# A change to a kernel

A Trainium2 kernel in raw Bass. Each change is traced through the code before it is run; then its result is given, and at the end why.

## The inputs

From the reference program:

~~~python
kernel_name = 'mk_adaln_d1_jaxref_r8_1c12f7'
~~~

The reference program's inputs, by name, type and shape:

~~~text
L0_attn_hidden_states: float32 [4, 512, 256]
L0_attn_Wq: float32 [2048, 256]
L0_attn_bq: float32 [2048]
L0_attn_Wk: float32 [2048, 256]
L0_attn_bk: float32 [2048]
L0_attn_Wv: float32 [2048, 256]
L0_attn_bv: float32 [2048]
L0_attn_Wo: float32 [256, 2048]
L0_attn_bo: float32 [256]
L0_ffn_W_fc: float32 [1024, 256]
L0_ffn_W_proj: float32 [256, 1024]
L0_c: float32 [4, 256]
L0_wmod: float32 [256, 1536]
~~~

## The kernel

This version passes the check below. Parts that the changes do not touch are left out, as marked.

~~~python
from contextlib import ExitStack
import numpy as np
import concourse.bass as bass
from concourse import mybir
F32 = mybir.dt.float32
F16 = mybir.dt.float16
BF16 = mybir.dt.bfloat16
ALU = mybir.AluOpType
ACT = mybir.ActivationFunctionType
AX_X = mybir.AxisListType.X
P = 128
B, S, D, H, HD, F = 4, 512, 256, 16, 128, 1024
INNER = H * HD
DC = D // P
FC = F // P
QT = S // P
J = 4
QUADS = H // J
GROUP = 64
HID = 3
NG = 2 * F * D // P // GROUP
W_SCALE = 16.0
WO_SCALE = 64.0
P_SCALE = 1024.0
CTX_UNSCALE = 1.0 / P_SCALE
OUT_UNSCALE = 1.0 / (W_SCALE * WO_SCALE)
LN_EPS = 1e-5
RMS_EPS = float(np.finfo(np.float32).eps)
MASKED = -1e30
SA, CA, GA, SB, CB, GB = range(6)
S_OFF = {3: 0, 2: 512, 0: 896, 1: 1024}
S_COLS = 1280
S_BANKS = [(3,), (2, 0), (1,)]
T_OFF = {0: 0, 1: 512, 3: 896, 2: 1024}
T_USES = [(0,), (1, 3), (2,)]
T_WIDTH = [512, 512, 256]
def adaln_block(nc, xT, wqkvT, bqkv, woT, bvT, bo, wfc, wproj, cT, wmod, rope, out):
    with ExitStack() as ctx:
        def sb(name, shape, dt):
            return ctx.enter_context(nc.sbuf_tensor(name, shape, dt))
        def sem(name):
            return ctx.enter_context(nc.semaphore(name))
        w_split = sb("w_split", [P, 2, 3, DC, INNER], F16)
# ... lines 44 to 49 left out
        stage_w = arena[:, 0:3072].rearrange("p (m c n) -> p m c n", m=3, c=DC)
# ... lines 51 to 68 left out
        wmod_sb = residual[:, :, :, :].rearrange("p k c n -> p (k c n)").rearrange("p (c n) -> p c n", c=DC)
# ... lines 70 to 88 left out
        c_sb = sb("c_sb", [P, DC * B], F32)
# ... lines 90 to 92 left out
        c_silu = sb("c_silu", [P, DC, B], F32)
        mod = sb("mod", [P, 6, DC, B], F32)
# ... lines 95 to 102 left out
        t_scale = sb("t_scale", [P, NG], BF16)
        t_thr = sb("t_thr", [P, NG], F32)
        def pbank(name, shape=(P, 512), dt=F32):
            return ctx.enter_context(nc.psum_tensor(name, list(shape), dt))
        qk_bank = [pbank("q_bank"), pbank("k_bank")]
        s_bank = pbank("s_bank", (P, 3, 512))
        s_flat = s_bank[:, :, :].rearrange("p a n -> p (a n)")
        t_bank = [pbank("t_bank0"), pbank("t_bank1")]
        ctx_bank = pbank("ctx_bank")
        x_loaded, c_loaded, wmod_loaded, rope_loaded, bias_loaded = map(
            sem, ("x_loaded", "c_loaded", "wmod_loaded", "rope_loaded", "bias_loaded"))
        w_loaded, wo_loaded, tern_loaded, xres_loaded, out_stored = map(
            sem, ("w_loaded", "wo_loaded", "tern_loaded", "xres_loaded", "out_stored"))
        consts, w_hi, w_lo, wo_hi, wo_lo, bias_scaled = map(
            sem, ("consts", "w_hi", "w_lo", "wo_hi", "wo_lo", "bias_scaled"))
        c_exped, silu_step, mod_psum, mod_ready, gate_step, bo_psum, gates_ready = map(
            sem, ("c_exped", "silu_step", "mod_psum", "mod_ready", "gate_step", "bo_psum", "gates_ready"))
        tern_step, tern_parts, tern_signed = map(sem, ("tern_step", "tern_parts", "tern_signed"))
        t_full, t_free = sem("t_full"), sem("t_free")
        q_psum, k_psum, q_swap, k_swap, q_cos, k_cos = map(
            sem, ("q_psum", "k_psum", "q_swap", "k_swap", "q_cos", "k_cos"))
        rope_sin, rope_done, qk_hi, q_lo, k_lo = map(sem, ("rope_sin", "rope_done", "qk_hi", "q_lo", "k_lo"))
# ... lines 125 to 135 left out
        LN_USES = 2
        TURNS = 4
        MS_USES = 2
        QUAD_USES = 3 * J + QT
        FIRST_USES = LN_USES + TURNS + QT
        LOOP_BASE = LN_USES + FIRST_USES + 2 * (QUAD_USES + LN_USES)
        BATCH_USES = QUADS * QUAD_USES + LN_USES + FC + MS_USES
        class Uses:
            def __init__(self, base):
                self.base, self.n = base, 0
            def next(self):
                self.n += 1
                return self.base + (self.n - 1), t_bank[(self.n - 1) % 2]
        class Norm:
            def __init__(self, L, b, x, to, shift, scale, slots=slots_b):
                self.L, self.b, self.x, self.to, self.shift, self.scale = L, b, x, to, shift, scale
                self.d, self.sq, self.sum, self.rs = slots[:, 0:2], slots[:, 2:4], slots[:, 4], slots[:, 5]
        def first_norm(b):
            return Norm(b, b, x_in, h_split[:, :, :, b * S:(b + 1) * S], SA, CA,
                        slots_b if b < 2 else residual[:, :, :, :].rearrange("p k c n -> p (k c) n"))
        def second_norm(b):
            return Norm(b + B, b, x_mid, h2_split, SB, CB)
        def schedule(eng, quad, out_product, norm_step, ffn):
            for q in range(3):
                quad(q, 0, q * J, q * J - J, Uses(LN_USES + (q > 0) * (FIRST_USES + (q - 1) * (QUAD_USES + LN_USES))),
                     norm=first_norm(q + 1), first=q == 0)
            with eng.Fori(0, B - 1) as b:
                u = b * BATCH_USES + LOOP_BASE
                g = b * QUADS + QUADS
                quad(g - 1, b, 3 * J, 2 * J, Uses(u))
                quad(g, b + 1, 0, H - J, Uses(u + QUAD_USES))
                out_product(b)
                quad(g + 1, b + 1, J, 0, Uses(u + 2 * QUAD_USES), norm=second_norm(b))
                ffn(b, Uses(u + (3 * QUAD_USES + LN_USES)))
                quad(g + 2, b + 1, 2 * J, J, Uses(u + (3 * QUAD_USES + LN_USES + FC + MS_USES)))
            b, g = B - 1, B * QUADS
            u = b * BATCH_USES + LOOP_BASE
            quad(g - 1, b, 3 * J, 2 * J, Uses(u))
            quad(g, B, 0, H - J, Uses(u + QUAD_USES), drain=True)
            out_product(b)
            uses = Uses(u + QUAD_USES + 3 * J)
            for step in range(J):
                norm_step(step, second_norm(b), uses)
            ffn(b, uses)
        def column(i):
            return slice(i, i + 1) if isinstance(i, int) else bass.ds(i, 1)
        def runs(first, drain, j):
            return not drain, not (first and j == 0) and not (drain and j > 0), \
                (not first or j >= 2) and not (drain and j >= 2), \
                (not first or j >= 3) and not (drain and j >= 3), not first
        @block.sync
        def _(sp):
            def load_x(b):
                if b > 0:
                    sp.wait_ge(ln_squared, DC * b)
                    sp.wait_ge(ln_summed, b)
                sp.dma_start(x_in[:, :, :], xT[:, :, b * S:(b + 1) * S].rearrange("c p n -> p c n")).then_inc(x_loaded, 16)
            def load_w(q):
                if q > 0:
                    sp.wait_ge(w_hi, 3 * q)
                    sp.wait_ge(w_lo, 3 * q)
                for m in range(3):
                    sp.dma_start(stage_w[:, m], wqkvT[m, :, :, q * 512:(q + 1) * 512].rearrange("c p n -> p c n"))\
                        .then_inc(w_loaded, 16)
            load_x(0)
            sp.dma_start(c_sb[:, :], cT).then_inc(c_loaded, 16)
            sp.dma_start(bias_raw[:, :, :], bqkv).then_inc(bias_loaded, 16)
            sp.dma_start(bias_v[:, :], bvT).then_inc(bias_loaded, 16)
            sp.dma_start(bias_o[:, :], bo).then_inc(bias_loaded, 16)
            sp.dma_start(wmod_sb, wmod.rearrange("c p n -> p c n")).then_inc(wmod_loaded, 16)
            load_w(0)
            sp.dma_start(cos_sin[:, :, :], rope).then_inc(rope_loaded, 16)
            sp.dma_start(stage_t[:, 0:NG // 2].rearrange("p (c g) n -> p c g n", c=FC), wfc.rearrange("(c p) (g n) -> p c g n", p=P, n=GROUP)).then_inc(tern_loaded, 16)
            sp.dma_start(stage_t[:, NG // 2:NG].rearrange("p (c g) n -> p c g n", c=DC), wproj.rearrange("(c p) (g n) -> p c g n", p=P, n=GROUP)).then_inc(tern_loaded, 16)
            load_x(1)
            for q in range(1, QUADS):
                load_w(q)
            sp.wait_ge(w_hi, 3 * QUADS)
            sp.wait_ge(w_lo, 3 * QUADS)
            sp.dma_start(stage_wo, woT.rearrange("h p n -> p h n")).then_inc(wo_loaded, 16)
            load_x(2)
            load_x(3)
            sp.wait_ge(ln_lo, DC * B)
            sp.wait_ge(mod_psum, 1)
            for b in range(B):
                sp.dma_start(x_res, xT[:, :, b * S:(b + 1) * S].rearrange("c p n -> p c n")).then_inc(xres_loaded, 16)
                sp.wait_ge(y_done, DC * b + DC)
                sp.dma_start(out[:, :, b * S:(b + 1) * S].rearrange("c p n -> p c n"), y_out).then_inc(out_stored, 16)
                sp.wait_ge(out_stored, 16 * (b + 1))
        @block.gpsimd
        def _(pool):
            for tile, value in ((ident, 0.0), (ident_b, 0.0), (mask, 0.0), (ones_d, 1.0 / D), (ones_f, 1.0 / F)):
                nc.gpsimd.memset(tile[:, :], value).then_inc(consts, 1)
            pool.wait_ge(consts, 5)
            for tile in (ident, ident_b):
                nc.gpsimd.affine_select(out=tile[:, :], in_=tile[:, :], compare_op=ALU.not_equal, fill=1.0, base=0,
                                        pattern=[[-1, P]], channel_multiplier=1).then_inc(consts, 1)
            nc.gpsimd.affine_select(out=mask[:, :], in_=mask[:, :], compare_op=ALU.is_ge, fill=MASKED, base=0,
                                    pattern=[[-1, P]], channel_multiplier=1).then_inc(consts, 1)
            def norm_step(step, norm, uses):
                if step == 0:
                    if norm.shift == SB:
                        pool.wait_ge(x_mid_done, norm.b * DC + DC)
                    else:
                        pool.wait_ge(x_loaded, 16 * (norm.L + 1))
                        if norm.L > 0:
                            pool.wait_ge(ln_lo, DC * norm.L)
                    nc.gpsimd.tensor_tensor(norm.sum, norm.x[:, 0], norm.x[:, 1], ALU.add).then_inc(ln_summed, 1)
                if step == 1:
                    pool.wait_ge(ln_squared, DC * (norm.L + 1))
                    nc.gpsimd.tensor_tensor(norm.sum, norm.sq[:, 0], norm.sq[:, 1], ALU.add).then_inc(ln_varsum, 1)
            def quad(g, b, h_lead, h_lag, uses, norm=None, first=False, drain=False):
                for j in range(J):
                    n = g * J + j
# ... lines 250 to 263 left out
                    if split:
                        o = (j + 1) % 2
                        pool.wait_ge(qk_hi, n * 2 - 1)
                        nc.gpsimd.tensor_tensor(q_split[:, o, 1], rotated[:, o, 0], q_split[:, o, 0],
                                                ALU.subtract).then_inc(q_lo, 1)
                    if first and j == 1:
                        pool.wait_ge(tern_parts, 3)
                        pool.wait_ge(tern_step, 3)
                        nc.gpsimd.tensor_tensor(tern_sign, tern_sign, t_scale[:, :].unsqueeze(2).to_broadcast([P, NG, GROUP]),
                                                ALU.mult).then_inc(tern_signed, 1)
            def out_product(b):
                pass
            def ffn(b, uses):
                for c in range(1, FC):
# ... lines 278 to 280 left out
                    nc.gpsimd.tensor_tensor(ffn_acc, ffn_acc if c > 1 else ffn_sq[:, 0], ffn_sq[:, c % 2],
                                            ALU.add).then_inc(f_summed, 1)
                pool.wait_ge(f_rrms, b + 1)
                for m, evacuated in enumerate((y_out_act, y_out_dve)):
                    pool.wait_ge(evacuated, b + 1)
                    nc.gpsimd.tensor_tensor(y_out[:, m], y_out[:, m], ffn_rr, ALU.mult).then_inc(y_scaled, 1)
                for m in range(DC):
                    pool.wait_ge(y_scaled, b * DC + (m + 1))
                    nc.gpsimd.tensor_tensor(y_out[:, m], y_out[:, m], x_mid[:, m], ALU.add).then_inc(y_done, 1)
            for step in range(2):
                norm_step(step, first_norm(0), None)
            pool.wait_ge(rope_loaded, 16)
            schedule(pool, quad, out_product, norm_step, ffn)
        @block.scalar
        def _(act):
            def split_w(q):
                act.wait_ge(w_loaded, 48 * (q + 1))
                for m in range(3):
                    nc.scalar.activation(w_split[:, 0, m, :, q * 512:(q + 1) * 512], stage_w[:, m], ACT.Copy,
                                         scale=W_SCALE).then_inc(w_hi, 1)
            def inverse_root(x, log_done, done, count):
                nc.scalar.activation(x, x, ACT.Ln).then_inc(log_done, 1)
                act.wait_ge(log_done, count + 1)
                nc.scalar.activation(x, x, ACT.Exp, scale=-0.5).then_inc(done, 1)
            def norm_step(step, norm, uses):
                if step == 0:
                    u, _ = uses.next()
                    act.wait_ge(t_free, u + 1)
                    for c in range(DC):
                        nc.scalar.activation(norm.sq[:, c], norm.d[:, c], ACT.Square).then_inc(ln_squared, 1)
                if step == 1:
                    u, _ = uses.next()
                    act.wait_ge(t_free, u + 1)
                    inverse_root(norm.rs, ln_log, ln_rstd, norm.L)
                if step == 2:
                    for c in range(DC):
                        act.wait_ge(ln_mod, norm.L * DC + (c + 1))
                        nc.scalar.activation(norm.to[:, 0, c], norm.d[:, c], ACT.Copy).then_inc(ln_hi, 1)
            def swap_halves(n, i, psum_done, done, h, fresh):
                half = HD // 2
                act.wait_ge(psum_done, n + 1)
                if not fresh:
                    act.wait_ge(rope_done, n * 2 + (i - 1))
                nc.scalar.activation(swapped[0:half, i], qk_bank[i][half:HD, :], ACT.Identity,
                                     bias=bias_qk[half:HD, i, column(h)])
                nc.scalar.activation(swapped[half:HD, i], qk_bank[i][0:half, :], ACT.Identity,
                                     bias=bias_qk[0:half, i, column(h)]).then_inc(done, 1)
            def ctx_high(n, h):
                act.wait_ge(ctx_psum, n - 3)
                nc.scalar.activation(ctx_split[:, 0, h], ctx_bank[:, :], ACT.Copy, scale=CTX_UNSCALE).then_inc(ctx_hi, 1)
            def quad(g, b, h_lead, h_lag, uses, norm=None, first=False, drain=False):
                for j in range(J):
                    n = g * J + j
                    project, split, score, _, value = runs(first, drain, j)
                    for use, w in enumerate(T_WIDTH):
                        if value:
                            u, bank = uses.next()
                            act.wait_ge(t_full, u + 1)
                            nc.scalar.activation(pT_split[:, 0, 512 * use:512 * use + w], bank[:, 0:w],
                                                 ACT.Copy).then_inc(pT_hi, 1)
                        if use == 0 and value and j > 0:
                            ctx_high(n - 1, h_lag + j - 1)
# ... lines 343 to 346 left out
                    if split:
# ... lines 348 to 350 left out
                        for i, to in enumerate((q_split, k_split)):
                            act.wait_ge(rope_done, n * 2 + (i - 1))
                            nc.scalar.activation(to[:, o, 0], rotated[:, o, i], ACT.Copy).then_inc(qk_hi, 1)
                    if norm:
                        norm_step(j, norm, uses)
                    if score:
                        for bank, tiles in enumerate(S_BANKS):
                            act.wait_ge(max_done, n * 3 + (bank - 5))
                            for qt in tiles:
                                o, w = S_OFF[qt], P * (qt + 1)
                                nc.scalar.activation(prob[:, j % 2, o:o + w], s_flat[:, o:o + w], ACT.Exp,
                                                     bias=neg_max[:, j % 2, qt:qt + 1],
                                                     accum_out=row_sum[:, j % 2, qt:qt + 1]).then_inc(exp_done, 1)
                    if first and j < QUADS - 1:
                        split_w(j + 1)
                    if first and j == 0:
                        act.wait_ge(tern_loaded, 32)
                        nc.scalar.activation(tern_wb, stage_t, ACT.Copy).then_inc(tern_parts, 1)
                        act.wait_ge(mod_psum, 1)
                        act.wait_ge(tern_parts, 1)
                        nc.scalar.activation(tern_abs, tern_wb, ACT.Abs).then_inc(tern_parts, 1)
                        nc.scalar.activation(tern_sign, tern_wb, ACT.Sign).then_inc(tern_parts, 1)
                    if first and j == B - 1:
                        act.wait_ge(tern_step, 6)
                        act.wait_ge(wo_loaded, 16)
                        nc.scalar.activation(wo_split[:, 0], stage_wo, ACT.Copy, scale=WO_SCALE).then_inc(wo_hi, 1)
                        for _ in range(TURNS):
                            uses.next()
                for tt in range(QT):
                    if project:
                        u, bank = uses.next()
                        act.wait_ge(t_full, u + 1)
                        nc.scalar.activation(v_split[:, 0, tt], bank[:, :], ACT.Copy).then_inc(v_hi, 1)
                    if value and tt == 0:
                        ctx_high(n, h_lag + J - 1)
            def out_product(b):
                act.wait_ge(gates_ready, 1)
                act.wait_ge(xres_loaded, b * 16 + 16)
                for m in range(DC):
                    nc.scalar.activation(x_res[:, m], x_res[:, m], ACT.Identity,
                                         bias=gate_bo[:, m, column(b)]).then_inc(res_biased, 1)
            def ffn(b, uses):
                for c in range(FC):
# ... lines 394 to 399 left out
                    if c >= HID:
                        act.wait_ge(y_chunk, b * FC + (c - HID + 1))
                    nc.scalar.activation(hid_split[:, c % HID, 0], ffn_h[:, c % 2], ACT.Copy).then_inc(f_hi, 1)
                    if c >= 2:
                        act.wait_ge(f_summed, b * (FC - 1) + max(c - 2, 1))
                    nc.scalar.activation(ffn_sq[:, c % 2], ffn_h[:, c % 2], ACT.Square).then_inc(f_squared, 1)
                act.wait_ge(y_chunk, b * FC + FC)
                nc.scalar.activation(y_out[:, 0], qk_bank[0][:, :], ACT.Copy,
                                     scale=gate[:, 1, 0, column(b)]).then_inc(y_out_act, 1)
                for _ in range(MS_USES):
                    u, _ = uses.next()
                act.wait_ge(t_free, u + 1)
                inverse_root(ffn_rr, f_log, f_rrms, b)
            nc.scalar.preload_act_table_set("natural_log_exp_and_others")
            act.wait_ge(c_loaded, 16)
            nc.scalar.activation(c_exp[:, :], c_sb[:, :], ACT.Exp, scale=-1.0).then_inc(c_exped, 1)
            split_w(0)
            uses = Uses(0)
            for step in range(J):
                norm_step(step, first_norm(0), uses)
            act.wait_ge(bias_scaled, 1)
            schedule(act, quad, out_product, norm_step, ffn)
        @block.vector
        def _(dve):
            def split_w(q):
                dve.wait_ge(w_loaded, 48 * (q + 1))
                for m in range(3):
                    dve.wait_ge(w_hi, 3 * q + m + 1)
                    nc.vector.scalar_tensor_tensor(out=w_split[:, 1, m, :, q * 512:(q + 1) * 512], in0=stage_w[:, m],
                                                   scalar=W_SCALE, in1=w_split[:, 0, m, :, q * 512:(q + 1) * 512],
                                                   op0=ALU.mult, op1=ALU.subtract).then_inc(w_lo, 1)
            def norm_step(step, norm, uses):
                x, L = norm.x, norm.L
                if step == 0:
                    u, bank = uses.next()
                    dve.wait_ge(t_full, u + 1)
                    nc.vector.tensor_tensor(norm.d[:, 0], x[:, 0], bank[:, :], ALU.subtract)
                    nc.vector.tensor_tensor(norm.d[:, 1], x[:, 1], bank[:, :], ALU.subtract).then_inc(t_free, 1)
                if step == 1:
                    u, bank = uses.next()
                    dve.wait_ge(t_full, u + 1)
                    nc.vector.tensor_scalar(norm.rs, bank[:, :], LN_EPS, None, ALU.add).then_inc(t_free, 1)
                if step == 2:
                    dve.wait_ge(ln_rstd, L + 1)
                    for c in range(DC):
                        nc.vector.tensor_tensor(norm.d[:, c], norm.d[:, c], norm.rs, ALU.mult).then_inc(ln_norm, 1)
                    for c in range(DC):
                        dve.wait_ge(ln_norm, L * DC + (c + 1))
                        nc.vector.tensor_scalar(norm.d[:, c], norm.d[:, c], mod[:, norm.scale, c, column(norm.b)],
                                                mod[:, norm.shift, c, column(norm.b)], ALU.mult, ALU.add).then_inc(ln_mod, 1)
                if step == 3:
                    for c in range(DC):
                        dve.wait_ge(ln_hi, L * DC + (c + 1))
                        nc.vector.tensor_tensor(norm.to[:, 1, c], norm.d[:, c], norm.to[:, 0, c],
                                                ALU.subtract).then_inc(ln_lo, 1)
            def times_cos(n, i, swap_done, done, h, fresh):
                dve.wait_ge(swap_done, n + 1)
                if not fresh:
                    dve.wait_ge(rope_done, n * 2 + (i - 1))
                nc.vector.scalar_tensor_tensor(out=turned[:, i], in0=qk_bank[i][:, :], scalar=bias_qk[:, i, column(h)],
                                               in1=cos_sin[:, 0], op0=ALU.add, op1=ALU.mult).then_inc(done, 1)
            def scale_probs(n, slot):
                dve.wait_ge(exp_done, n * 4 - 8)
                nc.vector.reciprocal(row_rcp[:, slot], row_sum[:, slot]).then_inc(rcp_done, 1)
                dve.wait_ge(rcp_done, n - 2)
                for qt in (3, 2, 0, 1):
                    o, w = S_OFF[qt], P * (qt + 1)
                    last = nc.vector.tensor_scalar(prob[:, slot, o:o + w], prob[:, slot, o:o + w],
                                                   row_rcp[:, slot, qt:qt + 1], P_SCALE, ALU.mult, ALU.mult)
                last.then_inc(prob_done, 1)
            def ctx_low(n, h):
                dve.wait_ge(ctx_hi, n - 3)
                nc.vector.scalar_tensor_tensor(out=ctx_split[:, 1, h], in0=ctx_bank[:, :], scalar=CTX_UNSCALE,
                                               in1=ctx_split[:, 0, h], op0=ALU.mult, op1=ALU.subtract).then_inc(ctx_free, 1)
            def quad(g, b, h_lead, h_lag, uses, norm=None, first=False, drain=False):
                for j in range(J):
                    n = g * J + j
                    project, split, score, normalise, value = runs(first, drain, j)
                    for use, w in enumerate(T_WIDTH):
                        if value:
# ... lines 480 to 482 left out
                            nc.vector.tensor_tensor(pT_split[:, 1, cols], bank[:, 0:w], pT_split[:, 0, cols],
                                                    ALU.subtract).then_inc(t_free, 1)
                        if use == 0 and normalise:
                            scale_probs(n, 1 - j % 2)
# ... lines 487 to 492 left out
                    for bank, tiles in enumerate(S_BANKS):
                        if score:
                            dve.wait_ge(s_psum, n * 3 + (bank - 5))
                            for qt in tiles:
                                o, w = S_OFF[qt], P * (qt + 1)
                                last = nc.vector.tensor_reduce(neg_max[:, j % 2, qt:qt + 1], s_flat[:, o:o + w], AX_X,
                                                               ALU.max, negate=True)
                            last.then_inc(max_done, 1)
                    if split:
                        o = (j + 1) % 2
                        dve.wait_ge(qk_hi, n * 2)
                        nc.vector.tensor_tensor(k_split[:, o, 1], rotated[:, o, 1], k_split[:, o, 0],
                                                ALU.subtract).then_inc(k_lo, 1)
                    if project:
                        times_cos(n, 1, k_swap, k_cos, h_lead + j, first and j == 0)
                    if first and j < QUADS - 1:
                        split_w(j + 1)
                    if first and j == 1:
                        ternary_masks()
                    if first and j == 2:
                        ternary_products()
                    if first and j == B - 1:
                        dve.wait_ge(wo_hi, 1)
                        nc.vector.scalar_tensor_tensor(out=wo_split[:, 1], in0=stage_wo, scalar=WO_SCALE, in1=wo_split[:, 0],
                                                       op0=ALU.mult, op1=ALU.subtract).then_inc(wo_lo, 1)
                        make_gates()
                        move_ternary(uses)
                for tt in range(QT):
                    if project:
                        _, bank = uses.next()
                        dve.wait_ge(v_hi, g * QT + (tt + 1))
                        nc.vector.tensor_tensor(v_split[:, 1, tt], bank[:, :], v_split[:, 0, tt],
                                                ALU.subtract).then_inc(t_free, 1)
                    if value and tt == 0:
                        ctx_low(n, h_lag + J - 1)
            def make_gates():
                flat = [mod[:, k].rearrange("p c b -> p (c b)") for k in (GA, GB)]
                for i in range(2):
                    nc.vector.tensor_scalar(gate_sign[:, i], flat[i], 0.0, 2.0, ALU.is_ge, ALU.mult).then_inc(gate_step, 1)
                    nc.vector.tensor_scalar(gate_mag[:, i], flat[i], -1.0, None, ALU.mult).then_inc(gate_step, 1)
                dve.wait_ge(gate_step, 4)
                for i in range(2):
                    nc.vector.tensor_tensor(gate_mag[:, i], gate_mag[:, i], flat[i], ALU.max).then_inc(gate_step, 1)
                dve.wait_ge(gate_step, 6)
                for i in range(2):
                    nc.vector.tensor_scalar(gate_mag[:, i], gate_mag[:, i], 0.25, None, ALU.max).then_inc(gate_step, 1)
                dve.wait_ge(bo_psum, 1)
                nc.vector.tensor_tensor(bo_eff[:, :], ctx_bank[:, 96:96 + DC], bias_o[:, :], ALU.add).then_inc(ctx_free, 1)
                dve.wait_ge(ctx_free, 1)
                dve.wait_ge(gate_step, 8)
                for i in range(2):
                    nc.vector.scalar_tensor_tensor(out=gate[:, i].rearrange("p c b -> p (c b)"), in0=gate_sign[:, i],
                                                   scalar=-1.0, in1=gate_mag[:, i], op0=ALU.add, op1=ALU.mult)\
                        .then_inc(gate_step, 1)
                dve.wait_ge(gate_step, 10)
                for m in range(DC):
                    nc.vector.tensor_scalar(gate_bo[:, m], gate[:, 0, m], bo_eff[:, m:m + 1], None, ALU.mult)\
                        .then_inc(gate_step, 1)
                dve.wait_ge(gate_step, 12)
                nc.vector.tensor_scalar(gate[:, 0], gate[:, 0], OUT_UNSCALE, None, ALU.mult).then_inc(gates_ready, 1)
            def wide(x):
                return x[:, :].unsqueeze(2).to_broadcast([P, NG, GROUP])
            def ternary_masks():
                dve.wait_ge(tern_parts, 2)
                nc.vector.tensor_reduce(t_sum[:, :], tern_abs, AX_X, ALU.add).then_inc(tern_step, 1)
                dve.wait_ge(tern_step, 1)
                nc.vector.tensor_scalar(t_mean[:, :], t_sum[:, :], 1.0 / GROUP, None, ALU.mult).then_inc(tern_step, 1)
                dve.wait_ge(tern_step, 2)
                nc.vector.tensor_scalar(t_scale[:, :], t_mean[:, :], 1e-8, None, ALU.max).then_inc(tern_step, 1)
                dve.wait_ge(tern_step, 3)
                nc.vector.tensor_scalar(t_thr[:, :], t_scale[:, :], 0.5 + 2.0 ** -9, None, ALU.mult).then_inc(tern_step, 1)
                dve.wait_ge(tern_step, 4)
                dve.wait_ge(tern_parts, 3)
                nc.vector.tensor_tensor(tern_mask, tern_abs, wide(t_thr), ALU.is_gt).then_inc(tern_step, 1)
            def ternary_products():
                dve.wait_ge(tern_step, 5)
                dve.wait_ge(tern_signed, 1)
                nc.vector.tensor_tensor(tern_q, tern_mask, tern_sign, ALU.mult).then_inc(tern_step, 1)
            def move_ternary(uses):
                for turn in range(TURNS):
                    u, bank = uses.next()
                    dve.wait_ge(t_full, u + 1)
                    dst = w1T[:, turn] if turn < DC else w2T[:, (turn - DC) * FC // 2:(turn - DC + 1) * FC // 2]\
                        .rearrange("p c n -> p (c n)")
                    nc.vector.tensor_copy(dst, bank[:, :].bitcast(BF16)).then_inc(t_free, 1)
            def out_product(b):
                for m in range(DC):
                    dve.wait_ge(wo_psum, b * DC + (m + 1))
                    dve.wait_ge(res_biased, b * DC + (m + 1))
                    nc.vector.scalar_tensor_tensor(out=x_mid[:, m], in0=qk_bank[m][:, :], scalar=gate[:, 0, m, column(b)],
                                                   in1=x_res[:, m], op0=ALU.mult, op1=ALU.add).then_inc(x_mid_done, 1)
            def ffn(b, uses):
                for c in range(FC + 1):
                    if c < FC:
                        u, bank = uses.next()
                        dve.wait_ge(t_full, u + 1)
                        if c >= 2:
                            dve.wait_ge(f_relu2, b * FC + (c - 1))
                        nc.vector.tensor_scalar(ffn_relu[:, c % 2], bank[:, :], 0.0, None, ALU.max).then_inc(t_free, 1)
                    if c > 0:
                        dve.wait_ge(f_hi, b * FC + c)
                        nc.vector.tensor_tensor(hid_split[:, (c - 1) % HID, 1], ffn_h[:, (c - 1) % 2],
                                                hid_split[:, (c - 1) % HID, 0], ALU.subtract).then_inc(f_lo, 1)
                dve.wait_ge(y_chunk, b * FC + FC)
                nc.vector.tensor_scalar(y_out[:, 1], qk_bank[1][:, :], gate[:, 1, 1, column(b)], None,
                                        ALU.mult).then_inc(y_out_dve, 1)
                half = S // MS_USES
                for part in range(MS_USES):
                    u, bank = uses.next()
                    dve.wait_ge(t_full, u + 1)
                    nc.vector.tensor_scalar(ffn_rr[:, part * half:(part + 1) * half], bank[:, 0:half], RMS_EPS, None,
                                            ALU.add).then_inc(t_free, 1)
            dve.wait_ge(c_exped, 1)
            nc.vector.tensor_scalar(c_den[:, :], c_exp[:, :], 1.0, None, ALU.add).then_inc(silu_step, 1)
            dve.wait_ge(silu_step, 1)
            nc.vector.reciprocal(c_rcp[:, :], c_den[:, :]).then_inc(silu_step, 1)
            dve.wait_ge(silu_step, 2)
            nc.vector.tensor_tensor(c_silu[:, :, :].rearrange("p c b -> p (c b)"), c_sb[:, :], c_rcp[:, :],
                                    ALU.mult).then_inc(silu_step, 1)
            dve.wait_ge(bias_loaded, 48)
            nc.vector.tensor_scalar(bias_qk[:, :, :], bias_raw[:, :, :], W_SCALE, None, ALU.mult).then_inc(bias_scaled, 1)
            dve.wait_ge(mod_psum, 1)
            for k in range(6):
                nc.vector.tensor_scalar(mod[:, k].rearrange("p c b -> p (c b)"), ctx_bank[:, k * DC * B:(k + 1) * DC * B],
                                        1.0 if k in (CA, CB) else 0.0, None, ALU.add).then_inc(mod_ready, 1)
            dve.wait_ge(mod_ready, 6)
            split_w(0)
            uses = Uses(0)
            for step in range(J):
                norm_step(step, first_norm(0), uses)
            dve.wait_ge(rope_loaded, 16)
            dve.wait_ge(bias_scaled, 1)
            schedule(dve, quad, out_product, norm_step, ffn)
        @block.tensor
        def _(pe):
            def product(dst, parts, start=True, stop=True):
                for i, (lhsT, rhs) in enumerate(parts):
                    last = nc.tensor.matmul(dst, lhsT, rhs, start=start and i == 0, stop=stop and i == len(parts) - 1)
                return last
            def three(a, b):
                return [(a(0), b(0)), (a(0), b(1)), (a(1), b(0))]
            def norm_step(step, norm, uses):
                if step < 2:
                    u, bank = uses.next()
                    if not (isinstance(u, int) and u < 2):
                        pe.wait_ge(t_free, u - 1)
                    pe.wait_ge((ln_summed, ln_varsum)[step], norm.L + 1)
                    nc.tensor.matmul(bank[:, :], ones_d[:, :], norm.sum, start=True, stop=True).then_inc(t_full, 1)
            def project_head(n, i, b, h, done, free, fresh):
                if not fresh:
                    pe.wait_ge(free, n)
                parts = [p for c in range(DC) for p in three(
                    lambda t, c=c: w_split[:, t, i, c, bass.ds(h * HD, HD)],
                    lambda t, c=c: h_split[:, t, c, bass.ds(b * S, S)])]
                product(qk_bank[i][:, :], parts).then_inc(done, 1)
            def scores(n, j, fresh):
                pe.wait_ge(q_lo, n - 1)
                pe.wait_ge(k_lo, n - 1)
                for bank, tiles in enumerate(S_BANKS):
                    if not fresh:
                        pe.wait_ge(exp_done, n * 4 - 12 + (1, 3, 4)[bank])
                    for qt in tiles:
                        o, w = S_OFF[qt], P * (qt + 1)
                        product(s_flat[:, o:o + w], three(lambda t: q_split[:, j % 2, t, qt * P:(qt + 1) * P],
                                                          lambda t: k_split[:, j % 2, t, 0:w]), stop=False)
                        last = nc.tensor.matmul(s_flat[:, o + w - P:o + w], ident_b[:, :], mask[:, :], start=False, stop=True)
                    last.then_inc(s_psum, 1)
# ... lines 660 to 670 left out
            def apply_values(n, j, uses, fresh):
                pe.wait_ge(t_free, uses.base + uses.n)
                if not fresh:
                    pe.wait_ge(ctx_free, n - 3)
                for kt in range(QT):
                    w = (QT - kt) * P
                    parts = three(lambda t: v_split[:, t, kt, j * HD:(j + 1) * HD],
                                  lambda t: pT_split[:, t, T_OFF[kt]:T_OFF[kt] + w])
                    last = product(ctx_bank[:, kt * P:S], parts, start=kt == 0, stop=kt == QT - 1)
                last.then_inc(ctx_psum, 1)
            def project_values(b, h, uses, fresh):
                for tt in range(QT):
                    u, bank = uses.next()
                    pe.wait_ge(t_free, u - 1)
                    parts = [p for c in range(DC) for p in three(
                        lambda t, c=c: h_split[:, t, c, bass.ds(b * S + tt * P, P)],
                        lambda t, c=c: w_split[:, t, 2, c, bass.ds(h * HD, J * HD)])]
                    product(bank[:, :], parts).then_inc(t_full, 1)
            def quad(g, b, h_lead, h_lag, uses, norm=None, first=False, drain=False):
                if not drain:
                    pe.wait_ge(ln_lo, (b + 1) * DC)
                if isinstance(g, int) and g < QUADS:
                    pe.wait_ge(w_lo, 3 * (g + 1))
                if norm and norm.shift == SB:
                    pe.wait_ge(x_mid_done, norm.b * DC + DC)
# ... lines 696 to 705 left out
                        project_head(n, 1, b, h_lead + j, k_psum, k_cos, first and j == 0)
                    if value:
                        turn_probs(n, j, 2, uses)
                    if norm:
                        norm_step(j, norm, uses)
                    if score:
                        scores(n, j, first and j == 2)
                    if value:
                        apply_values(n, j, uses, False)
                if first:
                    effective_bias()
                    turn_ternary(uses)
                if project:
                    project_values(b, h_lead, uses, first)
            def effective_bias():
                pe.wait_ge(wo_loaded, 16)
                pe.wait_ge(bias_loaded, 48)
                pe.wait_ge(mod_ready, 6)
                for m in range(DC):
                    last = product(ctx_bank[:, 96 + m:97 + m],
                                   [(stage_wo[:, h, m * P:(m + 1) * P], bias_v[:, h:h + 1]) for h in range(H)])
                last.then_inc(bo_psum, 1)
            def turn_ternary(uses):
                pe.wait_ge(tern_step, 6)
                w1 = tern_q[:, 0:NG // 2].rearrange("p g n -> p (g n)").rearrange("p (c d) -> p c d", c=FC)
                w2 = tern_q[:, NG // 2:NG].rearrange("p g n -> p (g n)").rearrange("p (m f) -> p m f", m=DC)
                for turn in range(TURNS):
                    u, bank = uses.next()
                    pe.wait_ge(t_free, u - 1)
                    to = bank[:, :].bitcast(BF16)
                    for k in range(8):
                        if turn < DC:
                            block_in = w1[:, k, turn * P:(turn + 1) * P]
                        else:
                            c, m = (turn - DC) * FC // 2 + k // DC, k % DC
                            block_in = w2[:, m, c * P:(c + 1) * P]
                        last = nc.tensor.transpose(to[:, k * P:(k + 1) * P], block_in, ident_b[:, :])
                    last.then_inc(t_full, 1)
            def out_product(b):
                heads = b * H + H
                pe.wait_ge(w_lo, 3 * QUADS)
                pe.wait_ge(wo_lo, 1)
                pe.wait_ge(ctx_free, heads + 1)
# ... lines 749 to 753 left out
                    def part(h, **ends):
                        return product(qk_bank[m][:, :], three(lambda t: wo_split[:, t, h, m * P:(m + 1) * P],
                                                               lambda t: ctx_split[:, t, h]), **ends)
# ... lines 757 to 760 left out
            def ffn(b, uses):
# ... lines 762 to 766 left out
                for c in range(FC + 2):
# ... lines 768 to 772 left out
                    if c >= 2:
                        pe.wait_ge(f_lo, b * FC + (c - 1))
                        for m in range(DC):
                            last = product(qk_bank[m][:, :], [(w2T[:, c - 2, m * P:(m + 1) * P], hid_split[:, (c - 2) % HID, t])
                                                              for t in range(2)], start=c == 2, stop=c == FC + 1)
                        last.then_inc(y_chunk, 1)
                pe.wait_ge(f_summed, b * (FC - 1) + (FC - 1))
                half = S // MS_USES
                for part in range(MS_USES):
                    u, bank = uses.next()
                    pe.wait_ge(t_free, u - 1)
                    nc.tensor.matmul(bank[:, 0:half], ones_f[:, :], ffn_acc[:, part * half:(part + 1) * half],
                                     start=True, stop=True).then_inc(t_full, 1)
                pe.wait_ge(y_out_act, b + 1)
                pe.wait_ge(y_out_dve, b + 1)
            pe.wait_ge(silu_step, 3)
            pe.wait_ge(wmod_loaded, 16)
            for k in range(6 * DC):
                last = product(ctx_bank[:, k * B:(k + 1) * B],
                               [(wmod_sb[:, c, k * P:(k + 1) * P], c_silu[:, c]) for c in range(DC)])
            last.then_inc(mod_psum, 1)
            pe.wait_ge(consts, 8)
            uses = Uses(0)
            for step in range(2):
                norm_step(step, first_norm(0), uses)
            schedule(pe, quad, out_product, norm_step, ffn)
def _rope_tables():
    d = np.arange(0, HD, 2, dtype=np.float32) / np.float32(HD)
    inv_freq = np.float32(1.0) / np.power(np.float32(10000.0), d)
    angle = (np.arange(S, dtype=np.float32)[:, None] * inv_freq[None, :]).astype(np.float64).T
    scale = float(HD) ** -0.25 / W_SCALE
    cos, sin = np.cos(angle) * scale, np.sin(angle) * scale
    table = np.stack([np.concatenate([cos, cos]), np.concatenate([-sin, sin])], 1)
    return np.ascontiguousarray(table.astype(np.float32))
def kernel(**inputs):
# ... lines 808 to 825 left out
    args = [nc.dram_tensor(k, v.shape, mybir.dt.from_np(v.dtype), kind="ExternalInput").ap() for k, v in arrays.items()]
    out = nc.dram_tensor("out_T", (DC, P, B * S), F32, kind="ExternalOutput").ap()
# ... lines 828 to 831 left out
~~~

## The check

Each version is built for the chip and then run in the instruction-level simulator with its race detector on. The run must end, and the outputs must be finite and agree with the reference within bounds. A version can fail by a data race, a semaphore race, a deadlock, NaN or inf, wrong values, a read of memory that it has not written, or a refusal by the build. The simulator fills memory that was never written with NaN and refuses most reads of bytes that still belong to an earlier tile. The race detector takes semaphore waits and drains, with what follows from them, as order. Queue order serves between TensorE's matmuls and transposes, except in the row-tile case below; on another engine it does not order a compute instruction's write after an earlier compute instruction's read, whatever the distance. It also counts as data races, when nothing orders them, two engines on one PSUM bank and 32-partition quadrant, reads included; two matmuls from different row tiles of one tiling mode into one bank and quadrant; and two Pool instructions in which different Q7 cores both read or both write the same 16 partitions, the cores being counted from each operand's start partition. A wait on an engine's compute instruction covers its earlier compute instructions. Most reads of SBUF or PSUM bytes last written under another tensor's name are refused, padding included.

## Change 1, to the kernel above

~~~diff
--- before.py
+++ after.py
@@ -109,10 +109,11 @@
         s_flat = s_bank[:, :, :].rearrange("p a n -> p (a n)")
         t_bank = [pbank("t_bank0"), pbank("t_bank1")]
         ctx_bank = pbank("ctx_bank")
-        x_loaded, c_loaded, wmod_loaded, rope_loaded, bias_loaded = map(
-            sem, ("x_loaded", "c_loaded", "wmod_loaded", "rope_loaded", "bias_loaded"))
-        w_loaded, wo_loaded, tern_loaded, xres_loaded, out_stored = map(
-            sem, ("w_loaded", "wo_loaded", "tern_loaded", "xres_loaded", "out_stored"))
+        x_loaded, c_loaded, rope_loaded, bias_loaded = map(sem, ("x_loaded", "c_loaded", "rope_loaded", "bias_loaded"))
+        wmod_loaded = [sem("wmod_loaded_a"), sem("wmod_loaded_b")]
+        w_loaded = [sem("wq_loaded"), sem("wk_loaded"), sem("wv_loaded")]
+        wo_loaded, tern_loaded, xres_loaded, out_stored = map(
+            sem, ("wo_loaded", "tern_loaded", "xres_loaded", "out_stored"))
         consts, w_hi, w_lo, wo_hi, wo_lo, bias_scaled = map(
             sem, ("consts", "w_hi", "w_lo", "wo_hi", "wo_lo", "bias_scaled"))
         c_exped, silu_step, mod_psum, mod_ready, gate_step, bo_psum, gates_ready = map(
@@ -196,15 +197,20 @@
                     sp.wait_ge(w_lo, 3 * q)
                 for m in range(3):
                     sp.dma_start(stage_w[:, m], wqkvT[m, :, :, q * 512:(q + 1) * 512].rearrange("c p n -> p c n"))\
-                        .then_inc(w_loaded, 16)
+                        .then_inc(w_loaded[m], 16)
+            def load_wmod(first, kinds, part):
+                cols = slice(first * D, (first + kinds) * D)
+                sp.dma_start(wmod_sb[:, :, cols], wmod[:, :, cols].rearrange("c p n -> p c n"))\
+                    .then_inc(wmod_loaded[part], 16)
+            sp.dma_start(c_sb[:, :], cT).then_inc(c_loaded, 16)
             load_x(0)
-            sp.dma_start(c_sb[:, :], cT).then_inc(c_loaded, 16)
+            load_wmod(SA, 2, 0)
+            load_w(0)
             sp.dma_start(bias_raw[:, :, :], bqkv).then_inc(bias_loaded, 16)
             sp.dma_start(bias_v[:, :], bvT).then_inc(bias_loaded, 16)
             sp.dma_start(bias_o[:, :], bo).then_inc(bias_loaded, 16)
-            sp.dma_start(wmod_sb, wmod.rearrange("c p n -> p c n")).then_inc(wmod_loaded, 16)
-            load_w(0)
             sp.dma_start(cos_sin[:, :, :], rope).then_inc(rope_loaded, 16)
+            load_wmod(GA, 4, 1)
             sp.dma_start(stage_t[:, 0:NG // 2].rearrange("p (c g) n -> p c g n", c=FC), wfc.rearrange("(c p) (g n) -> p c g n", p=P, n=GROUP)).then_inc(tern_loaded, 16)
             sp.dma_start(stage_t[:, NG // 2:NG].rearrange("p (c g) n -> p c g n", c=DC), wproj.rearrange("(c p) (g n) -> p c g n", p=P, n=GROUP)).then_inc(tern_loaded, 16)
             load_x(1)
@@ -216,7 +222,7 @@
             load_x(2)
             load_x(3)
             sp.wait_ge(ln_lo, DC * B)
-            sp.wait_ge(mod_psum, 1)
+            sp.wait_ge(mod_psum, 2)
             for b in range(B):
                 sp.dma_start(x_res, xT[:, :, b * S:(b + 1) * S].rearrange("c p n -> p c n")).then_inc(xres_loaded, 16)
                 sp.wait_ge(y_done, DC * b + DC)
@@ -293,11 +299,10 @@
             schedule(pool, quad, out_product, norm_step, ffn)
         @block.scalar
         def _(act):
-            def split_w(q):
-                act.wait_ge(w_loaded, 48 * (q + 1))
-                for m in range(3):
-                    nc.scalar.activation(w_split[:, 0, m, :, q * 512:(q + 1) * 512], stage_w[:, m], ACT.Copy,
-                                         scale=W_SCALE).then_inc(w_hi, 1)
+            def split_w(q, m):
+                act.wait_ge(w_loaded[m], 16 * (q + 1))
+                nc.scalar.activation(w_split[:, 0, m, :, q * 512:(q + 1) * 512], stage_w[:, m], ACT.Copy,
+                                     scale=W_SCALE).then_inc(w_hi, 1)
             def inverse_root(x, log_done, done, count):
                 nc.scalar.activation(x, x, ACT.Ln).then_inc(log_done, 1)
                 act.wait_ge(log_done, count + 1)
@@ -362,11 +367,12 @@
                                                      bias=neg_max[:, j % 2, qt:qt + 1],
                                                      accum_out=row_sum[:, j % 2, qt:qt + 1]).then_inc(exp_done, 1)
                     if first and j < QUADS - 1:
-                        split_w(j + 1)
+                        for m in range(3):
+                            split_w(j + 1, m)
                     if first and j == 0:
                         act.wait_ge(tern_loaded, 32)
                         nc.scalar.activation(tern_wb, stage_t, ACT.Copy).then_inc(tern_parts, 1)
-                        act.wait_ge(mod_psum, 1)
+                        act.wait_ge(mod_psum, 2)
                         act.wait_ge(tern_parts, 1)
                         nc.scalar.activation(tern_abs, tern_wb, ACT.Abs).then_inc(tern_parts, 1)
                         nc.scalar.activation(tern_sign, tern_wb, ACT.Sign).then_inc(tern_parts, 1)
@@ -413,21 +419,19 @@
             nc.scalar.preload_act_table_set("natural_log_exp_and_others")
             act.wait_ge(c_loaded, 16)
             nc.scalar.activation(c_exp[:, :], c_sb[:, :], ACT.Exp, scale=-1.0).then_inc(c_exped, 1)
-            split_w(0)
             uses = Uses(0)
-            for step in range(J):
+            for step in range(3):
                 norm_step(step, first_norm(0), uses)
+                split_w(0, step)
             act.wait_ge(bias_scaled, 1)
             schedule(act, quad, out_product, norm_step, ffn)
         @block.vector
         def _(dve):
-            def split_w(q):
-                dve.wait_ge(w_loaded, 48 * (q + 1))
-                for m in range(3):
-                    dve.wait_ge(w_hi, 3 * q + m + 1)
-                    nc.vector.scalar_tensor_tensor(out=w_split[:, 1, m, :, q * 512:(q + 1) * 512], in0=stage_w[:, m],
-                                                   scalar=W_SCALE, in1=w_split[:, 0, m, :, q * 512:(q + 1) * 512],
-                                                   op0=ALU.mult, op1=ALU.subtract).then_inc(w_lo, 1)
+            def split_w(q, m):
+                dve.wait_ge(w_hi, 3 * q + m + 1)
+                nc.vector.scalar_tensor_tensor(out=w_split[:, 1, m, :, q * 512:(q + 1) * 512], in0=stage_w[:, m],
+                                               scalar=W_SCALE, in1=w_split[:, 0, m, :, q * 512:(q + 1) * 512],
+                                               op0=ALU.mult, op1=ALU.subtract).then_inc(w_lo, 1)
             def norm_step(step, norm, uses):
                 x, L = norm.x, norm.L
                 if step == 0:
@@ -441,6 +445,7 @@
                     nc.vector.tensor_scalar(norm.rs, bank[:, :], LN_EPS, None, ALU.add).then_inc(t_free, 1)
                 if step == 2:
                     dve.wait_ge(ln_rstd, L + 1)
+                    dve.wait_ge(mod_ready, 2 if norm.shift == SA else 6)
                     for c in range(DC):
                         nc.vector.tensor_tensor(norm.d[:, c], norm.d[:, c], norm.rs, ALU.mult).then_inc(ln_norm, 1)
                     for c in range(DC):
@@ -506,7 +511,10 @@
                     if project:
                         times_cos(n, 1, k_swap, k_cos, h_lead + j, first and j == 0)
                     if first and j < QUADS - 1:
-                        split_w(j + 1)
+                        for m in range(3):
+                            split_w(j + 1, m)
+                    if first and j == 0:
+                        take_mod(GA, 4, 2)
                     if first and j == 1:
                         ternary_masks()
                     if first and j == 2:
@@ -526,6 +534,7 @@
                     if value and tt == 0:
                         ctx_low(n, h_lag + J - 1)
             def make_gates():
+                dve.wait_ge(mod_ready, 6)
                 flat = [mod[:, k].rearrange("p c b -> p (c b)") for k in (GA, GB)]
                 for i in range(2):
                     nc.vector.tensor_scalar(gate_sign[:, i], flat[i], 0.0, 2.0, ALU.is_ge, ALU.mult).then_inc(gate_step, 1)
@@ -602,6 +611,11 @@
                     dve.wait_ge(t_full, u + 1)
                     nc.vector.tensor_scalar(ffn_rr[:, part * half:(part + 1) * half], bank[:, 0:half], RMS_EPS, None,
                                             ALU.add).then_inc(t_free, 1)
+            def take_mod(first, kinds, part):
+                dve.wait_ge(mod_psum, part)
+                for k in range(first, first + kinds):
+                    nc.vector.tensor_scalar(mod[:, k].rearrange("p c b -> p (c b)"), ctx_bank[:, k * DC * B:(k + 1) * DC * B],
+                                            1.0 if k in (CA, CB) else 0.0, None, ALU.add).then_inc(mod_ready, 1)
             dve.wait_ge(c_exped, 1)
             nc.vector.tensor_scalar(c_den[:, :], c_exp[:, :], 1.0, None, ALU.add).then_inc(silu_step, 1)
             dve.wait_ge(silu_step, 1)
@@ -609,17 +623,17 @@
             dve.wait_ge(silu_step, 2)
             nc.vector.tensor_tensor(c_silu[:, :, :].rearrange("p c b -> p (c b)"), c_sb[:, :], c_rcp[:, :],
                                     ALU.mult).then_inc(silu_step, 1)
+            uses = Uses(0)
+            norm_step(0, first_norm(0), uses)
+            take_mod(SA, 2, 1)
+            norm_step(1, first_norm(0), uses)
+            split_w(0, 0)
             dve.wait_ge(bias_loaded, 48)
             nc.vector.tensor_scalar(bias_qk[:, :, :], bias_raw[:, :, :], W_SCALE, None, ALU.mult).then_inc(bias_scaled, 1)
-            dve.wait_ge(mod_psum, 1)
-            for k in range(6):
-                nc.vector.tensor_scalar(mod[:, k].rearrange("p c b -> p (c b)"), ctx_bank[:, k * DC * B:(k + 1) * DC * B],
-                                        1.0 if k in (CA, CB) else 0.0, None, ALU.add).then_inc(mod_ready, 1)
-            dve.wait_ge(mod_ready, 6)
-            split_w(0)
-            uses = Uses(0)
-            for step in range(J):
-                norm_step(step, first_norm(0), uses)
+            norm_step(2, first_norm(0), uses)
+            split_w(0, 1)
+            norm_step(3, first_norm(0), uses)
+            split_w(0, 2)
             dve.wait_ge(rope_loaded, 16)
             dve.wait_ge(bias_scaled, 1)
             schedule(dve, quad, out_product, norm_step, ffn)
@@ -712,11 +726,20 @@
                         scores(n, j, first and j == 2)
                     if value:
                         apply_values(n, j, uses, False)
+                    if first and j == 0:
+                        pe.wait_ge(mod_ready, 2)
+                        modulations(GA, 4, 2)
                 if first:
                     effective_bias()
                     turn_ternary(uses)
                 if project:
                     project_values(b, h_lead, uses, first)
+            def modulations(first, kinds, part):
+                pe.wait_ge(wmod_loaded[part - 1], 16)
+                for k in range(first * DC, (first + kinds) * DC):
+                    last = product(ctx_bank[:, k * B:(k + 1) * B],
+                                   [(wmod_sb[:, c, k * P:(k + 1) * P], c_silu[:, c]) for c in range(DC)])
+                last.then_inc(mod_psum, 1)
             def effective_bias():
                 pe.wait_ge(wo_loaded, 16)
                 pe.wait_ge(bias_loaded, 48)
@@ -785,16 +808,12 @@
                                      start=True, stop=True).then_inc(t_full, 1)
                 pe.wait_ge(y_out_act, b + 1)
                 pe.wait_ge(y_out_dve, b + 1)
+            pe.wait_ge(consts, 8)
             pe.wait_ge(silu_step, 3)
-            pe.wait_ge(wmod_loaded, 16)
-            for k in range(6 * DC):
-                last = product(ctx_bank[:, k * B:(k + 1) * B],
-                               [(wmod_sb[:, c, k * P:(k + 1) * P], c_silu[:, c]) for c in range(DC)])
-            last.then_inc(mod_psum, 1)
-            pe.wait_ge(consts, 8)
             uses = Uses(0)
-            for step in range(2):
-                norm_step(step, first_norm(0), uses)
+            norm_step(0, first_norm(0), uses)
+            modulations(SA, 2, 1)
+            norm_step(1, first_norm(0), uses)
             schedule(pe, quad, out_product, norm_step, ffn)
 def _rope_tables():
     d = np.arange(0, HD, 2, dtype=np.float32) / np.float32(HD)
~~~

### Trace

1. Hunks in order.
- Semaphores: `wmod_loaded` becomes two, `w_loaded` becomes three.
- SP: `c_sb` goes first. `wmod` is loaded in columns 0:512 (part 0) and 512:1536 (part 1). `load_w(0)` moves before the biases.
- SP and ACT: two waits on `mod_psum` rise from 1 to 2.
- ACT: `split_w(q, m)` does one matrix. The first three are interleaved with norm steps 0 to 2.
- DVE: `split_w(q, m)` drops its wait on `w_loaded`. `norm_step` 2 gains a wait on `mod_ready`. `take_mod(GA, 4, 2)` comes at first quad, j = 0. `make_gates` gains a wait on 6. The prologue is reordered.
- PE: `modulations` runs in two parts, the second at the end of j = 0 of the first quad.

2. Column arithmetic. `load_wmod(SA, 2, 0)` covers 0:512 and `modulations(SA, 2, 1)` reads k = 0..3, which is k*128 up to 512. The second pair covers 512:1536 and k = 4..11. In `ctx_bank` part 1 writes columns 0:16 and part 2 writes 16:48. `take_mod(SA, 2, 1)` reads 0:8 and 8:16; `take_mod(GA, 4, 2)` reads 16:48. With GA = 2 and four kinds, all of 2..5 are taken, and CA and CB still get 1.0. `wmod_loaded[part - 1]` matches the DMA's index in both calls.

3. `w_loaded[m]`. Each semaphore gets one DMA per q. ACT waits for `16 * (q + 1)`. Could load q+1 help meet the wait for q? SP issues it only after `sp.wait_ge(w_hi, 3 * q)` and the matching `w_lo`, and ACT's third `w_hi` of the previous round follows its waits on all three semaphores. Only one DMA per semaphore is in flight.

4. DVE's removed wait. `split_w(q, m)` on DVE reads `stage_w[:, m]`, which a DMA wrote. It waits for `w_hi >= 3q+m+1`. ACT alone increments `w_hi`, in the order q, m, and each activation follows `act.wait_ge(w_loaded[m], 16 * (q + 1))`. For q=0, m=1 the value 2 can only come from the second activation. The DMA is ordered through ACT, and so is the read of `w_split[:, 0, m]`.

5. Prologue, run by hand for a cycle.
- Pool: sum, `ln_summed` = 1 after `x_loaded` 16.
- PE: `consts` 8, `silu_step` 3, then use 0, `t_full` = 1; then part 1, `mod_psum` = 1.
- DVE: three silu steps, then norm step 0 (`t_free` = 1), then `take_mod` (`mod_ready` = 2).
- ACT: `t_free` 1 is met, squares, `ln_squared` = 2, then `split_w(0, 0)`, `w_hi` = 1.
- Pool: `ln_varsum` = 1. PE: use 1, `t_full` = 2. DVE: step 1, `t_free` = 2, then `split_w(0, 0)` on `w_hi` 1, then the bias.
- ACT: `inverse_root`, `ln_rstd` = 1, `split_w(0, 1)`, `w_hi` = 2, then waits for `ln_mod`.
- DVE: step 2 needs `ln_rstd` 1 and `mod_ready` 2, gives `ln_mod` 2; `split_w(0, 1)` needs `w_hi` 2, which ACT gave before its wait.
- ACT: `ln_hi` = 2, `split_w(0, 2)`. DVE: step 3, then `split_w(0, 2)` on `w_hi` 3.
Every wait is met by something issued earlier, and ACT's lost step 3 had no body. No cycle arises here.

6. Data in the prologue. Does DVE step 2 read `norm.d` before step 0's writes land? `ln_rstd` 1 follows ACT's wait on `t_free` 2, which follows DVE step 1, and a wait on an engine's compute instruction covers its earlier compute instructions. Does step 2 read `mod` scalars too early? The Trainium skill's VectorE page warns that the pipeline drain does not make a same-engine read-after-write safe; `dve.wait_ge(mod_ready, 2 if norm.shift == SA else 6)` orders exactly the SA and CA writes. DVE reads `c_sb` after `c_exped`, and `x` after `t_full` 1, which descends from `x_loaded`. `bias_qk` moved later, yet both ACT and DVE still wait for `bias_scaled` before `schedule`.

7. `ctx_bank` between PE and DVE. Part 2 writes a bank that DVE read for part 1. Reads by DVE and writes by PE on one bank are a collision even in disjoint columns. PE has `pe.wait_ge(mod_ready, 2)` immediately before `modulations(GA, 4, 2)`, and the first two increments are the two reads. `take_mod(GA, 4, 2)` waits for `mod_psum` 2. Part 2's `start` clears the bank's written-bits but not its data, and each group in the bank finishes before the next starts, so nothing is lost. The next PE write is `effective_bias`, behind `mod_ready` 6. In the first quad `value` is `not first`, hence false, so `apply_values` stays out.

8. First quad, j = 0, for a cycle. PE projects, does use 0 for norm L=1 (needs `ln_summed` 2), then part 2, which needs `mod_ready` 2 and the DMA `wmod_loaded[1]`, issued with no wait before it. Pool's sum needs `x_loaded` 32; SP's `load_x(1)` waits for `ln_squared` 2 and `ln_summed` 1, both from the prologue. ACT does its norm step, `split_w(1, 0..2)`, then `tern_loaded`, `mod_psum` 2. DVE does `split_w(1, m)` on `w_hi` 4, 5, 6 and then `take_mod`. SP's `load_w(1)` needs `w_hi` 3 and `w_lo` 3. PE's part 2 depends on nothing after these points. DVE's norm call and the start of PE's loop over j in the quad lie in the left-out lines; they are unchanged.

9. Bytes under `wmod_sb`, which is a view of `residual`: these must now live until part 2 has read them. Who may overwrite them sooner?
- ACT's `tern_abs` and `tern_sign` follow `act.wait_ge(mod_psum, 2)`. Pool's product on `tern_sign` follows `tern_parts` 3. DVE's `tern_mask` at j = 1 follows `take_mod` of j = 0, which waited for `mod_psum` 2.
- `first_norm(2)` uses `residual` slots in q = 1. Pool writes `norm.sum` after `ln_lo` 4, from DVE's step 3 at j = 3 of q = 0, after the `mod_psum` 2 wait. DVE's and ACT's slot writes come later still.
- `first_norm(1)` uses `slots_b`, whose definition is left out. The choice of `slots_b` for b < 2 against `residual` otherwise points to a separate place.
- `tern_wb` is written before the `mod_psum` wait. Its placement is left out; nothing printed puts it over `residual`.
- SP's `x_res` load has `sp.wait_ge(mod_psum, 2)`.
DMA part 1 writes columns disjoint from those PE reads in part 1.

10. Correction to step 9's list: `mod` itself has later readers. `make_gates` reads GA and GB after `mod_ready` 6. Second norms have `shift == SB` and wait for 6. First norms use SA and CA only. `effective_bias` keeps its 6.

11. Reuse of `d` by L=1: DVE writes it after `t_full`, whose PE matmul follows `ln_lo` 2 in `quad`, so step 3's reads of L=0 are ordered. `t_free` and `t_full` counts are unchanged, because `modulations` takes no use. Three extra semaphores against the 256 on the core, of which some are reserved, are slight. Operands keep their kinds, and the new DMAs slice rows contiguously in the last dim.

12. Weighing. No fault was found in any printed line. The riskiest new access is PE's part 2 write into `ctx_bank` after DVE's reads, closed by `pe.wait_ge(mod_ready, 2)`; next is the longer life of `wmod_sb`, closed by the raised `mod_psum` waits so far as the aliases can be seen. What remains is an unseen alias of `residual` written during the first quad's j = 0. The forecast is a pass.

Verdict before the run: it passes the check (chance of passing: 88 in 100).

### Result

The version passed the check.

## Why change 1 passed

A near version failed with a semaphore race:

~~~text
SemaphoreRace: PE (I-4425) waits for semaphore $102 wmod_loaded >= 16, which can be met by SP (I-54) (incremented it to 16) and also by SP (I-62) (incremented it to 32): on hardware the wait may pass after either.
~~~

From that version to this one:

~~~diff
--- before.py
+++ after.py
@@ -110,8 +110,9 @@
         t_bank = [pbank("t_bank0"), pbank("t_bank1")]
         ctx_bank = pbank("ctx_bank")
-        x_loaded, c_loaded, wmod_loaded, rope_loaded, bias_loaded = map(
-            sem, ("x_loaded", "c_loaded", "wmod_loaded", "rope_loaded", "bias_loaded"))
-        w_loaded, wo_loaded, tern_loaded, xres_loaded, out_stored = map(
-            sem, ("w_loaded", "wo_loaded", "tern_loaded", "xres_loaded", "out_stored"))
+        x_loaded, c_loaded, rope_loaded, bias_loaded = map(sem, ("x_loaded", "c_loaded", "rope_loaded", "bias_loaded"))
+        wmod_loaded = [sem("wmod_loaded_a"), sem("wmod_loaded_b")]
+        w_loaded = [sem("wq_loaded"), sem("wk_loaded"), sem("wv_loaded")]
+        wo_loaded, tern_loaded, xres_loaded, out_stored = map(
+            sem, ("wo_loaded", "tern_loaded", "xres_loaded", "out_stored"))
         consts, w_hi, w_lo, wo_hi, wo_lo, bias_scaled = map(
             sem, ("consts", "w_hi", "w_lo", "wo_hi", "wo_lo", "bias_scaled"))
@@ -197,11 +198,12 @@
                 for m in range(3):
                     sp.dma_start(stage_w[:, m], wqkvT[m, :, :, q * 512:(q + 1) * 512].rearrange("c p n -> p c n"))\
-                        .then_inc(w_loaded, 16)
-            def load_wmod(first, kinds):
+                        .then_inc(w_loaded[m], 16)
+            def load_wmod(first, kinds, part):
                 cols = slice(first * D, (first + kinds) * D)
-                sp.dma_start(wmod_sb[:, :, cols], wmod[:, :, cols].rearrange("c p n -> p c n")).then_inc(wmod_loaded, 16)
+                sp.dma_start(wmod_sb[:, :, cols], wmod[:, :, cols].rearrange("c p n -> p c n"))\
+                    .then_inc(wmod_loaded[part], 16)
             sp.dma_start(c_sb[:, :], cT).then_inc(c_loaded, 16)
             load_x(0)
-            load_wmod(SA, 2)
+            load_wmod(SA, 2, 0)
             load_w(0)
             sp.dma_start(bias_raw[:, :, :], bqkv).then_inc(bias_loaded, 16)
@@ -209,5 +211,5 @@
             sp.dma_start(bias_o[:, :], bo).then_inc(bias_loaded, 16)
             sp.dma_start(cos_sin[:, :, :], rope).then_inc(rope_loaded, 16)
-            load_wmod(GA, 4)
+            load_wmod(GA, 4, 1)
             sp.dma_start(stage_t[:, 0:NG // 2].rearrange("p (c g) n -> p c g n", c=FC), wfc.rearrange("(c p) (g n) -> p c g n", p=P, n=GROUP)).then_inc(tern_loaded, 16)
             sp.dma_start(stage_t[:, NG // 2:NG].rearrange("p (c g) n -> p c g n", c=DC), wproj.rearrange("(c p) (g n) -> p c g n", p=P, n=GROUP)).then_inc(tern_loaded, 16)
@@ -299,5 +301,5 @@
         def _(act):
             def split_w(q, m):
-                act.wait_ge(w_loaded, 48 * q + 16 * (m + 1))
+                act.wait_ge(w_loaded[m], 16 * (q + 1))
                 nc.scalar.activation(w_split[:, 0, m, :, q * 512:(q + 1) * 512], stage_w[:, m], ACT.Copy,
                                      scale=W_SCALE).then_inc(w_hi, 1)
@@ -734,5 +736,5 @@
                     project_values(b, h_lead, uses, first)
             def modulations(first, kinds, part):
-                pe.wait_ge(wmod_loaded, 16 * part)
+                pe.wait_ge(wmod_loaded[part - 1], 16)
                 for k in range(first * DC, (first + kinds) * DC):
                     last = product(ctx_bank[:, k * B:(k + 1) * B],
~~~

The easiest place to break was the DMA completion counts. SP issues `load_wmod(SA, 2, 0)` and `load_wmod(GA, 4, 1)` with no wait between them, so both can be in flight while PE waits for the first. In the near version both incremented one `wmod_loaded`, and PE waited for `16 * part`. The message names that wait, `wmod_loaded >= 16`, met by SP (I-54) or SP (I-62). The Trainium skill's DMA page gives the hardware reason: a semaphore counts up to 16 engine completions, so a second DMA's early ones can fill the first one's count. The rule that decides is the one behind the message: an increment that a wait for a DMA does not count must be ordered after the wait or after the increments that it counts.

Here `pe.wait_ge(wmod_loaded[part - 1], 16)` waits on a semaphore with exactly one DMA. The near version's `48 * q + 16 * (m + 1)` on a shared `w_loaded` had the same shape: three DMAs in flight and intermediate waits. The run stopped at the other one, so that hazard is not run, but `act.wait_ge(w_loaded[m], 16 * (q + 1))` removes it, since the next round is issued only after `w_hi` and `w_lo`.

The kernel before the change was protected otherwise: one `wmod` DMA, and waits for the full `48 * (q + 1)`.

The trace in hindsight. The forecast was right. Step 3 decided the `w_loaded` half with its one DMA per semaphore in flight. For `wmod`, step 2 checked only that the index matches, and step 8 noted that no wait precedes the second DMA; neither said that two DMAs in flight with no order between them need two semaphores when a wait counts only the first, and step 12 ranked `ctx_bank` first.

Step 8, "use 0 for norm L=1": the first quad has `Uses(LN_USES)`, so u = 2.

Steps 8 and 9 rested on left-out lines for the start of PE's loop over j in the quad, `slots_b` and `tern_wb`. The pass settles those doubts for the simulator.

To carry over. When one load is split so that a consumer can start on the first part, check for each wait for less than the full total that every other DMA's increment of its semaphore is ordered after the wait or after the increments that the wait counts.
